# Scheduling of the first tile's gathered-row transposes and placements among the hot-table matmuls

A Trainium2 kernel in raw Bass, reviewed for correctness before it was run.

## The reference

~~~python
import numpy as np
import jax
import jax.numpy as jnp
def _softmax(x, axis=-1):
    return jax.nn.softmax(x, axis=axis)
def _gelu(x):
    return jax.nn.gelu(x, approximate=True)
def _silu(x):
    return jax.nn.silu(x)
def _sigmoid(x):
    return jax.nn.sigmoid(x)
def _layernorm(x, axis=-1, eps=1e-05):
    m = jnp.mean(x, axis=axis, keepdims=True)
    v = jnp.var(x, axis=axis, keepdims=True)
    return (x - m) / jnp.sqrt(v + eps)
def _scatter_add(tgt, idx, src, axis=0):
    return tgt.at[idx].add(src)
def _segment_sum(src, seg, n):
    return jax.ops.segment_sum(src, seg, n)
kernel_name = 'mk_dlrm_tower_d1_rec_r8_90fccf'
def setup_inputs(seed: int=0):
    np.random.seed(seed)
    _w = jnp.asarray
    def _rec_inputs():
        import jax
        import jax.numpy as jnp
        _tk = jax.random.key(seed)
        ids = jnp.stack([jax.random.randint(jax.random.fold_in(_tk, 200 + f), (512,), 0, v, jnp.int32) for f, v in enumerate([1250, 1000, 1250, 1250, 12500, 1250, 125000, 1000, 12500, 1250, 1250, 1250, 12500, 1000, 12500, 12500, 1000, 12500, 1250, 1000, 1250, 1000, 12500, 1000, 1250, 1000])], axis=1)
        tbl_0 = 0.05 * jax.random.normal(jax.random.fold_in(_tk, 500 + 0), (1250, 128), jnp.float32)
        tbl_1 = 0.05 * jax.random.normal(jax.random.fold_in(_tk, 500 + 1), (1000, 128), jnp.float32)
        tbl_2 = 0.05 * jax.random.normal(jax.random.fold_in(_tk, 500 + 2), (1250, 128), jnp.float32)
        tbl_3 = 0.05 * jax.random.normal(jax.random.fold_in(_tk, 500 + 3), (1250, 128), jnp.float32)
        tbl_4 = 0.05 * jax.random.normal(jax.random.fold_in(_tk, 500 + 4), (12500, 128), jnp.float32)
        tbl_5 = 0.05 * jax.random.normal(jax.random.fold_in(_tk, 500 + 5), (1250, 128), jnp.float32)
        tbl_6 = 0.05 * jax.random.normal(jax.random.fold_in(_tk, 500 + 6), (125000, 128), jnp.float32)
        tbl_7 = 0.05 * jax.random.normal(jax.random.fold_in(_tk, 500 + 7), (1000, 128), jnp.float32)
        tbl_8 = 0.05 * jax.random.normal(jax.random.fold_in(_tk, 500 + 8), (12500, 128), jnp.float32)
        tbl_9 = 0.05 * jax.random.normal(jax.random.fold_in(_tk, 500 + 9), (1250, 128), jnp.float32)
        tbl_10 = 0.05 * jax.random.normal(jax.random.fold_in(_tk, 500 + 10), (1250, 128), jnp.float32)
        tbl_11 = 0.05 * jax.random.normal(jax.random.fold_in(_tk, 500 + 11), (1250, 128), jnp.float32)
        tbl_12 = 0.05 * jax.random.normal(jax.random.fold_in(_tk, 500 + 12), (12500, 128), jnp.float32)
        tbl_13 = 0.05 * jax.random.normal(jax.random.fold_in(_tk, 500 + 13), (1000, 128), jnp.float32)
        tbl_14 = 0.05 * jax.random.normal(jax.random.fold_in(_tk, 500 + 14), (12500, 128), jnp.float32)
        tbl_15 = 0.05 * jax.random.normal(jax.random.fold_in(_tk, 500 + 15), (12500, 128), jnp.float32)
        tbl_16 = 0.05 * jax.random.normal(jax.random.fold_in(_tk, 500 + 16), (1000, 128), jnp.float32)
        tbl_17 = 0.05 * jax.random.normal(jax.random.fold_in(_tk, 500 + 17), (12500, 128), jnp.float32)
        tbl_18 = 0.05 * jax.random.normal(jax.random.fold_in(_tk, 500 + 18), (1250, 128), jnp.float32)
        tbl_19 = 0.05 * jax.random.normal(jax.random.fold_in(_tk, 500 + 19), (1000, 128), jnp.float32)
        tbl_20 = 0.05 * jax.random.normal(jax.random.fold_in(_tk, 500 + 20), (1250, 128), jnp.float32)
        tbl_21 = 0.05 * jax.random.normal(jax.random.fold_in(_tk, 500 + 21), (1000, 128), jnp.float32)
        tbl_22 = 0.05 * jax.random.normal(jax.random.fold_in(_tk, 500 + 22), (12500, 128), jnp.float32)
        tbl_23 = 0.05 * jax.random.normal(jax.random.fold_in(_tk, 500 + 23), (1000, 128), jnp.float32)
        tbl_24 = 0.05 * jax.random.normal(jax.random.fold_in(_tk, 500 + 24), (1250, 128), jnp.float32)
        tbl_25 = 0.05 * jax.random.normal(jax.random.fold_in(_tk, 500 + 25), (1000, 128), jnp.float32)
        _rk = jax.random.fold_in(_tk, 7)
        r_dense_features = -0.000520686 + 1.00062 * jax.random.normal(jax.random.fold_in(_rk, 101), (512, 128), jnp.float32)
        W_top1 = 0.0405887 * jax.random.normal(jax.random.fold_in(_tk, 801), (607, 512), jnp.float32)
        W_top2 = 0.0441942 * jax.random.normal(jax.random.fold_in(_tk, 802), (512, 256), jnp.float32)
        W_top3 = 0.0625 * jax.random.normal(jax.random.fold_in(_tk, 803), (256, 1), jnp.float32)
        b_top1 = jnp.zeros((512,), jnp.float32)
        b_top2 = jnp.zeros((256,), jnp.float32)
        return (r_dense_features, ids, tbl_0, tbl_1, tbl_2, tbl_3, tbl_4, tbl_5, tbl_6, tbl_7, tbl_8, tbl_9, tbl_10, tbl_11, tbl_12, tbl_13, tbl_14, tbl_15, tbl_16, tbl_17, tbl_18, tbl_19, tbl_20, tbl_21, tbl_22, tbl_23, tbl_24, tbl_25, W_top1, b_top1, W_top2, b_top2, W_top3)
    r_dense_features, ids, tbl_0, tbl_1, tbl_2, tbl_3, tbl_4, tbl_5, tbl_6, tbl_7, tbl_8, tbl_9, tbl_10, tbl_11, tbl_12, tbl_13, tbl_14, tbl_15, tbl_16, tbl_17, tbl_18, tbl_19, tbl_20, tbl_21, tbl_22, tbl_23, tbl_24, tbl_25, W_top1, b_top1, W_top2, b_top2, W_top3 = _rec_inputs()
    def _L0_rec_setup():
        import jax, jax.numpy as jnp
        import numpy as np
        NUM_SPARSE = 26
        EMBED_DIM = 128
        BATCH = 2048
        key = jax.random.key(seed)
        k1, k2 = jax.random.split(key)
        dense_features = jax.random.normal(k1, (BATCH, EMBED_DIM), dtype=jnp.float32)
        sparse_features = jax.random.normal(k2, (BATCH, NUM_SPARSE, EMBED_DIM), dtype=jnp.float32)
        return {'dense_features': dense_features, 'sparse_features': sparse_features}
    _L0_rec_all = _L0_rec_setup()
    _L0_rec_in = {k: v for k, v in _L0_rec_all.items() if k in ()}
    del _L0_rec_all
    return {'r_dense_features': r_dense_features, 'ids': ids, 'tbl_0': tbl_0, 'tbl_1': tbl_1, 'tbl_2': tbl_2, 'tbl_3': tbl_3, 'tbl_4': tbl_4, 'tbl_5': tbl_5, 'tbl_6': tbl_6, 'tbl_7': tbl_7, 'tbl_8': tbl_8, 'tbl_9': tbl_9, 'tbl_10': tbl_10, 'tbl_11': tbl_11, 'tbl_12': tbl_12, 'tbl_13': tbl_13, 'tbl_14': tbl_14, 'tbl_15': tbl_15, 'tbl_16': tbl_16, 'tbl_17': tbl_17, 'tbl_18': tbl_18, 'tbl_19': tbl_19, 'tbl_20': tbl_20, 'tbl_21': tbl_21, 'tbl_22': tbl_22, 'tbl_23': tbl_23, 'tbl_24': tbl_24, 'tbl_25': tbl_25, 'W_top1': W_top1, 'b_top1': b_top1, 'W_top2': W_top2, 'b_top2': b_top2, 'W_top3': W_top3}
def reference(r_dense_features, ids, tbl_0, tbl_1, tbl_2, tbl_3, tbl_4, tbl_5, tbl_6, tbl_7, tbl_8, tbl_9, tbl_10, tbl_11, tbl_12, tbl_13, tbl_14, tbl_15, tbl_16, tbl_17, tbl_18, tbl_19, tbl_20, tbl_21, tbl_22, tbl_23, tbl_24, tbl_25, W_top1, b_top1, W_top2, b_top2, W_top3):
    import jax
    import jax.numpy as jnp
    def _L0_rec_ref(dense_features, sparse_features):
        import jax, jax.numpy as jnp
        import numpy as np
        NUM_SPARSE = 26
        EMBED_DIM = 128
        BATCH = 2048
        F = NUM_SPARSE + 1
        combined = jnp.concatenate([dense_features[:, None, :], sparse_features], axis=1)
        interactions = jnp.einsum('bfd,bgd->bfg', combined, combined)
        iu, ju = jnp.triu_indices(F, k=1)
        interactions_flat = interactions[:, iu, ju]
        return jnp.concatenate([dense_features, interactions_flat], axis=1)
    e = jnp.stack([tbl_0[ids[:, 0]], tbl_1[ids[:, 1]], tbl_2[ids[:, 2]], tbl_3[ids[:, 3]], tbl_4[ids[:, 4]], tbl_5[ids[:, 5]], tbl_6[ids[:, 6]], tbl_7[ids[:, 7]], tbl_8[ids[:, 8]], tbl_9[ids[:, 9]], tbl_10[ids[:, 10]], tbl_11[ids[:, 11]], tbl_12[ids[:, 12]], tbl_13[ids[:, 13]], tbl_14[ids[:, 14]], tbl_15[ids[:, 15]], tbl_16[ids[:, 16]], tbl_17[ids[:, 17]], tbl_18[ids[:, 18]], tbl_19[ids[:, 19]], tbl_20[ids[:, 20]], tbl_21[ids[:, 21]], tbl_22[ids[:, 22]], tbl_23[ids[:, 23]], tbl_24[ids[:, 24]], tbl_25[ids[:, 25]]], axis=1)
    z = _L0_rec_ref(r_dense_features, e)
    z = z.reshape(z.shape[0], -1)
    h = jnp.concatenate([z, r_dense_features], axis=1)
    h = jnp.maximum(h @ W_top1 + b_top1, 0.0)
    h = jnp.maximum(h @ W_top2 + b_top2, 0.0)
    y = h @ W_top3
    return y
_drawn_inputs = setup_inputs
def setup_inputs(seed=0):
    import zlib
    import numpy as np
    out = dict(_drawn_inputs(seed))
    spreads = {'b_top1': (0.0, 0.1), 'b_top2': (0.0, 0.1)}
    factors = {}
    for name, (base, spread) in spreads.items():
        noise = np.random.default_rng([zlib.crc32(name.encode()), seed]).standard_normal(out[name].shape)
        drawn = base * np.exp(spread * noise) if base else spread * noise
        out[name] = jnp.asarray(drawn.astype(out[name].dtype))
    for name, factor in factors.items():
        out[name] = (out[name] * factor).astype(out[name].dtype)
    return out
~~~

## The kernel before

This version passed the check below.

~~~python
from contextlib import ExitStack
import numpy as np
import concourse.bass as bass
from concourse import mybir
F32 = mybir.dt.float32
F32R = mybir.dt.float32r
I32 = mybir.dt.int32
ALU = mybir.AluOpType
ACT = mybir.ActivationFunctionType
TABLES = 26
FEATURES = TABLES + 1
SLOTS = 32
COLUMNS = 14
PAIR_PARTS = 4
HOT = (1, 7, 13, 16, 19, 21)
GATHERED = tuple(i for i in range(TABLES) if i not in HOT)
GATHERS = len(GATHERED) // 2
GROUPS = tuple(range(min(4, GATHERS - n)) for n in range(0, GATHERS, 4))
EARLY = (2, 4)
FEATURE_OF = (0, *(1 + i for i in HOT), *(1 + i for i in GATHERED))
def pair_places():
    for k in range(4):
        for g in range(SLOTS):
            for i in range(PAIR_PARTS):
                c = 4 * i + k
                if g >= FEATURES or c >= COLUMNS:
                    yield 32 * k + g, i, None, False
                elif c + 1 <= g <= c + 13:
                    yield 32 * k + g, i, (c, g), False
                elif c + 14 < FEATURES and g != c + 14:
                    yield 32 * k + g, i, (min(g, c + 14), max(g, c + 14)), True
                else:
                    yield 32 * k + g, i, None, False
def dlrm_program(nc, ids, gathered_tables, hot_ids, hot_tables, dense, w_dense, w_pairs, w2, columns,
                 late_rows, y):
    batch, dim = dense.shape
    P = 128
    tiles, units, unit = batch // P, 2, 64
    hidden1, hidden2 = w_pairs.shape[2], w2.shape[1]
    n1, n2 = hidden1 // P, hidden2 // P
    quads = 8
    halves = unit // 4 // quads
    n_hot = len(HOT)
    hot_rows = [next(r for r in range(P, 0, -1) if table.shape[0] % r == 0) for table in hot_tables]
    hot_parts = [table.shape[0] // r for table, r in zip(hot_tables, hot_rows)]
    max_parts = max(hot_parts)
    n_groups = len(GROUPS)
    ring = 8
    hot_list = [(n, c) for n in range(n_hot) for c in range(hot_parts[n])]
    act_share = [i for i, (n, c) in enumerate(hot_list) if c % 4 == 3]
    assert halves == 2 and n_groups == 3 and hidden1 == 512 and 1 + n_hot + 2 * GATHERS == FEATURES
    with ExitStack() as ctx:
        def sbuf(name, shape, dt=F32):
            return ctx.enter_context(nc.sbuf_tensor(name, shape, dt))
        def psum(name, shape):
            return ctx.enter_context(nc.psum_tensor(name, shape, F32))
        def sem(name):
            return ctx.enter_context(nc.semaphore(name))
        ids_sb = sbuf("ids_sb", [P, tiles * units + 1, GATHERS], I32)
        row_at = sbuf("row_at", [P, tiles * units, GATHERS], I32)
        rows = sbuf("rows", [P, tiles * units, GATHERS, dim])
        dense_rows = sbuf("dense_rows", [P, tiles, dim])
        whole_t = sbuf("whole_t", [P, 1 + n_hot, batch])
        features_t = sbuf("features_t", [P, P, SLOTS])
        pairs = sbuf("pairs", [P, 2, PAIR_PARTS, P])
        late_sb = sbuf("late_sb", [P, PAIR_PARTS], I32)
        w_pairs_sb = sbuf("w_pairs_sb", [P, PAIR_PARTS, hidden1])
        w_dense_sb = sbuf("w_dense_sb", [P, 2, hidden1])
        w_dense_sum = sbuf("w_dense_sum", [P, hidden1])
        w2_sb = sbuf("w2_sb", [P, n1, hidden2])
        columns_sb = sbuf("columns_sb", [P, n1 + n2 + n2])
        b1_sb, b2_sb, w3_sb = columns_sb[:, 0:n1], columns_sb[:, n1:n1 + n2], columns_sb[:, n1 + n2:n1 + 2 * n2]
        hidden1_t = sbuf("hidden1_t", [P, n1, P])
        hidden2_t = sbuf("hidden2_t", [P, 2, n2, P])
        y_row = sbuf("y_row", [1, batch])
        ident = sbuf("ident", [P, P])
        row_ids = sbuf("row_ids", [P, n_hot, max_parts])
        hot_ids_sb = sbuf("hot_ids_sb", [P, n_hot, batch], I32)
        table_sb = sbuf("table_sb", [P, n_hot, max_parts * dim])
        table_hi = sbuf("table_hi", [P, 3, max_parts * dim], F32R)
        table_lo = sbuf("table_lo", [P, 3, max_parts * dim], F32R)
        distance = sbuf("distance", [P, 2, batch])
        one_hot = sbuf("one_hot", [P, ring, batch], F32R)
        turn_ps = psum("turn_ps", [P, 3, 512])
        gram_ps = psum("gram_ps", [P, 2, quads, P])
        dense_ps = psum("dense_ps", [P, 512])
        ids_in, dense_in, rows_found = sem("ids_in"), sem("dense_in"), sem("rows_found")
        hot_in = [sem(f"hot_in{n}") for n in range(n_hot)]
        weights_in = sem("weights_in")
        w_dense_summed, start_zeroed = sem("w_dense_summed"), sem("start_zeroed")
        ident_zeroed, ident_made, row_ids_made = sem("ident_zeroed"), sem("ident_made"), sem("row_ids_made")
        hi_made, lo_made, distance_made = sem("hi_made"), sem("lo_made"), sem("distance_made")
        one_hot_dve, one_hot_act = sem("one_hot_dve"), sem("one_hot_act")
        one_hot_used, whole_made, dense_turned = sem("one_hot_used"), sem("whole_made"), sem("dense_turned")
        rows_in = [[sem(f"rows_in{at}_{n}") for n in range(n_groups)] for at in range(tiles * units)]
        turned = [[sem(f"turned{u}{n}") for n in range(n_groups)] for u in range(units)]
        placed_act, placed_dve, whole_placed = sem("placed_act"), sem("placed_dve"), sem("whole_placed")
        last_placed = sem("last_placed")
        gram_done, pairs_plain, pairs_whole = sem("gram_done"), sem("pairs_plain"), sem("pairs_whole")
        layer1_done, layer1_out = sem("layer1_done"), sem("layer1_out")
        layer2_done, layer2_out, layer2_out_dve = sem("layer2_done"), sem("layer2_out"), sem("layer2_out_dve")
        layer3_done, y_out, y_stored = sem("layer3_done"), sem("y_out"), sem("y_stored")
        n_weight_loads = 5
        act_groups, dve_groups = range(0, n_groups, 2), range(1, n_groups, 2)
        slots = features_t[:, :, :].rearrange("p b s -> p s b")
        flat_features = features_t[:, :, :].rearrange("p b s -> p (b s)")
        quad_rows = 3 * SLOTS + FEATURES
        def wait_placed(engine, t, u, n):
            if n in act_groups:
                engine.wait_ge(placed_act, (t * units + u) * len(act_groups) + n // 2 + 1)
            else:
                engine.wait_ge(placed_dve, (t * units + u) * len(dve_groups) + n // 2 + 1)
        def split_columns(n):
            c = hot_parts[n] * dim
            return [slice(0, c // 2), slice(c // 2, c)] if n == 0 else [slice(0, c)]
        def pieces_made(n):
            return sum(len(split_columns(before)) for before in range(n))
        def place(copy, u, n):
            slot = 1 + n_hot + 8 * n
            count = 2 * len(GROUPS[n])
            src = turn_ps[:, n, 0:count * unit].rearrange("p (s b) -> p s b", b=unit)
            return copy(slots[:, slot:slot + count, u * unit:(u + 1) * unit], src)
        def pair_block(t, u, half, j, k, first, count):
            at = FEATURES * j + first + k
            src = gram_ps[32 * j:32 * j + FEATURES, half, :, at:at + 4 * (count - 1) + 1:4].rearrange("p q i -> p i q")
            b = u * unit + half * quads * 4 + j
            return pairs[32 * k:32 * k + FEATURES, t % 2, 0:count, b:b + 4 * (quads - 1) + 1:4], src
        def hot_bank(n):
            return gram_ps[:, n % 2, 0:4, :].rearrange("p q c -> p (q c)")
        layer1_at = [dense_ps[:, m * P:(m + 1) * P] for m in range(n1)]
        layer2_at = [dense_ps[:, m * P:(m + 1) * P] for m in range(n2)]
        layer3_at = dense_ps[0:1, n2 * P:(n2 + 1) * P]
        last_layer1_at = [*(turn_ps[:, g, 0:P] for g in range(n_groups)), gram_ps[:, 0, 0, :]]
        last_layer2_at = [gram_ps[:, 0, 4, :], gram_ps[:, 1, 0, :]]
        last_layer3_at = gram_ps[0:1, 1, 4, :]
        y_line = y.rearrange("(o b) c -> o (b c)", o=1)
        with nc.Block() as block:
            @block.sync
            def _(sp):
                sp.dma_start(ids_sb[:, :, :], ids).then_inc(ids_in, 16)
                for n, table in enumerate(hot_tables):
                    sp.dma_start(hot_ids_sb[:, n, :], hot_ids[n:n + 1, :].broadcast_to([P, batch])).then_inc(hot_in[n], 16)
                    if n > 0:
                        sp.dma_start(table_sb[0:hot_rows[n], n, 0:hot_parts[n] * dim],
                                     table.rearrange("(p c) d -> p (c d)", c=hot_parts[n])).then_inc(hot_in[n], 16)
                sp.dma_start(late_sb[:, :], late_rows).then_inc(weights_in, 16)
                sp.dma_start(w_dense_sb[:, :, :], w_dense.rearrange("c p n -> p c n")).then_inc(weights_in, 16)
                sp.dma_start(w_pairs_sb[:, :, :], w_pairs).then_inc(weights_in, 16)
                sp.dma_start(w2_sb[:, :, :], w2.rearrange("(c p) n -> p c n", p=P)).then_inc(weights_in, 16)
                with sp.Fori(0, tiles - 2) as t:
                    sp.wait_ge(y_out, t + 1)
                    sp.dma_start(y_line[:, bass.ds(t * P, P)], y_row[0:1, bass.ds(t * P, P)]).then_inc(y_stored, 16)
                sp.wait_ge(y_out, tiles)
                sp.dma_start(y_line[:, (tiles - 2) * P:], y_row[0:1, (tiles - 2) * P:]).then_inc(y_stored, 16)
                sp.wait_ge(y_stored, 16 * (tiles - 1))
            @block.gpsimd
            def _(pool):
                nc.gpsimd.memset(ident[:, :], 0.0).then_inc(ident_zeroed, 1)
                for n in range(n_hot):
                    nc.gpsimd.iota(row_ids[:, n, 0:hot_parts[n]], pattern=[[1, hot_parts[n]]], base=0,
                                   channel_multiplier=hot_parts[n], allow_small_or_imprecise_dtypes=True).then_inc(row_ids_made, 1)
                pool.wait_ge(ident_zeroed, 1)
                nc.gpsimd.affine_select(out=ident[:, :], in_=ident[:, :], compare_op=ALU.not_equal, fill=1.0,
                                        base=0, pattern=[[-1, P]], channel_multiplier=1).then_inc(ident_made, 1)
                pool.wait_ge(rows_found, 1)
                for t in range(tiles):
                    for u in range(units):
                        for n, group in enumerate(GROUPS):
                            for m in group:
                                at = t * units + u
                                pool.indirect_dma_start(rows[:, at, 4 * n + m, :], None, gathered_tables,
                                                        bass.IndirectOffsetOnAxis(ap=row_at[:, at, 4 * n + m:4 * n + m + 1], axis=0)
                                                        ).then_inc(rows_in[at][n], 16)
            @block.scalar
            def _(act):
                act.dma_start(table_sb[0:hot_rows[0], 0, 0:hot_parts[0] * dim],
                              hot_tables[0].rearrange("(p c) d -> p (c d)", c=hot_parts[0])).then_inc(hot_in[0], 16)
                act.dma_start(dense_rows[:, :, :], dense.rearrange("(t p) d -> p t d", p=P)).then_inc(dense_in, 16)
                act.dma_start(columns_sb[:, :], columns).then_inc(weights_in, 16)
                def place_groups(t, u):
                    if t >= 1:
                        act.wait_ge(gram_done, ((t - 1) * units + u + 1) * halves)
                    for n in act_groups:
                        act.wait_ge(turned[u][n], t + 1)
                        place(act.copy, u, n).then_inc(placed_act, 1)
                def one_hot_part(i):
                    n, c = hot_list[i]
                    r = hot_rows[n]
                    at = act_share.index(i)
                    if at >= 2:
                        act.wait_ge(one_hot_act, at - 1)
                    nc.scalar.activation(distance[0:r, at % 2, :], hot_ids_sb[0:r, n, :], ACT.Abs, scale=-1.0,
                                         bias=row_ids[0:r, n, c:c + 1]).then_inc(distance_made, 1)
                    if i >= ring:
                        act.wait_ge(one_hot_used, i - ring + 1)
                    act.wait_ge(distance_made, at + 1)
                    nc.scalar.activation(one_hot[0:r, i % ring, :], distance[0:r, at % 2, :], ACT.Relu, scale=-1.0,
                                         bias=1.0).then_inc(one_hot_act, 1)
                def high_part(n):
                    act.wait_ge(hot_in[n], 32)
                    if n >= 3:
                        act.wait_ge(one_hot_used, sum(hot_parts[:n - 2]))
                    r = hot_rows[n]
                    for own in split_columns(n):
                        nc.scalar.activation(table_hi[0:r, n % 3, own], table_sb[0:r, n, own], ACT.Copy).then_inc(hi_made, 1)
                def copy_whole(n):
                    act.wait_ge(one_hot_used, sum(hot_parts[:n + 1]))
                    if n == n_hot - 1:
                        act.copy(features_t[:, :, n_hot], hot_bank(n)[:, 0:P]).then_inc(last_placed, 1)
                    nc.scalar.activation(whole_t[:, n + 1, :], hot_bank(n), ACT.Copy).then_inc(whole_made, 1)
                high_part(0)
                act.wait_ge(dense_turned, 1)
                nc.scalar.activation(whole_t[:, 0, :], turn_ps[:, 0, :], ACT.Copy).then_inc(whole_made, 1)
                high_part(1)
                act.wait_ge(row_ids_made, n_hot)
                for n in range(n_hot):
                    share = [i for i in act_share if hot_list[i][0] == n]
                    one_hot_part(share[0])
                    if n >= 1:
                        copy_whole(n - 1)
                    if n + 2 < n_hot:
                        high_part(n + 2)
                    for i in share[1:]:
                        one_hot_part(i)
                    if n - 1 in EARLY:
                        act.wait_ge(start_zeroed, 1)
                        place_groups(0, EARLY.index(n - 1))
                copy_whole(n_hot - 1)
                act.wait_ge(weights_in, 16 * n_weight_loads)
                def plain_pairs(t, u, half):
                    act.wait_ge(gram_done, (t * units + u) * halves + half + 1)
                    for j in range(4):
                        for k in range(4):
                            last = act.copy(*pair_block(t, u, half, j, k, 0, len(range(k, COLUMNS, 4))))
                        last.then_inc(pairs_plain, 1)
                def layer1_relu(t, at):
                    for m in range(n1):
                        if t < tiles - 1:
                            act.wait_ge(layer1_done, (t + 1) * n1)
                        else:
                            act.wait_ge(layer1_done, t * n1 + m + 1)
                        nc.scalar.activation(hidden1_t[:, m, :], at[m], ACT.Relu, bias=b1_sb[:, m:m + 1]).then_inc(layer1_out, 1)
                def layer2_relu(t, at, parts=range(n2)):
                    act.wait_ge(layer2_done, t + 1)
                    for m in parts:
                        nc.scalar.activation(hidden2_t[:, t % 2, m, :], at[m], ACT.Relu, bias=b2_sb[:, m:m + 1]).then_inc(layer2_out, 1)
                def results(t, at):
                    act.wait_ge(layer3_done, t + 1)
                    nc.scalar.activation(y_row[0:1, t * P:(t + 1) * P], at, ACT.Copy).then_inc(y_out, 1)
                for t in range(tiles):
                    plain_pairs(t, 0, 0)
                    if t >= 2:
                        results(t - 2, layer3_at)
                    plain_pairs(t, 0, 1)
                    if t == 0:
                        place_groups(1, 0)
                    if t >= 1:
                        place_groups(t, 1)
                        layer1_relu(t - 1, layer1_at)
                    plain_pairs(t, 1, 0)
                    if 1 <= t < tiles - 1:
                        place_groups(t + 1, 0)
                    plain_pairs(t, 1, 1)
                    if t >= 1:
                        layer2_relu(t - 1, layer2_at)
                layer1_relu(tiles - 1, last_layer1_at)
                layer2_relu(tiles - 1, last_layer2_at, range(n2 - 1))
                results(tiles - 2, layer3_at)
                results(tiles - 1, last_layer3_at)
            @block.vector
            def _(dve):
                nc.vector.memset(features_t[:, :, FEATURES:SLOTS], 0.0).then_inc(start_zeroed, 1)
                nc.vector.memset(pairs[:, :, :, :], 0.0).then_inc(start_zeroed, 1)
                dve.wait_ge(ids_in, 16)
                starts = ids_sb[:, tiles * units:, :].broadcast_to([P, tiles * units, GATHERS])
                nc.vector.tensor_tensor(row_at[:, :, :], ids_sb[:, 0:tiles * units, :], starts, ALU.add).then_inc(rows_found, 1)
                dve.wait_ge(row_ids_made, n_hot)
                def place_whole(t, u):
                    dve.wait_ge(gram_done, ((t - 1) * units + u + 1) * halves)
                    b = t * P + u * unit
                    nc.vector.tensor_copy(slots[:, 0:1 + n_hot, u * unit:(u + 1) * unit],
                                          whole_t[:, :, b:b + unit]).then_inc(whole_placed, 1)
                def place_groups(t, u):
                    if t >= 1:
                        dve.wait_ge(gram_done, ((t - 1) * units + u + 1) * halves)
                    for n in dve_groups:
                        dve.wait_ge(turned[u][n], t + 1)
                        place(nc.vector.tensor_copy, u, n).then_inc(placed_dve, 1)
                def low_part(n):
                    r = hot_rows[n]
                    for piece, own in enumerate(split_columns(n)):
                        dve.wait_ge(hi_made, pieces_made(n) + piece + 1)
                        nc.vector.tensor_tensor(table_lo[0:r, n % 3, own], table_sb[0:r, n, own],
                                                table_hi[0:r, n % 3, own].bitcast(F32), ALU.subtract).then_inc(lo_made, 1)
                low_part(0)
                for i, (n, c) in enumerate(hot_list):
                    r = hot_rows[n]
                    if c == 0:
                        dve.wait_ge(hot_in[n], 32)
                    if i not in act_share:
                        if i >= ring:
                            dve.wait_ge(one_hot_used, i - ring + 1)
                        nc.vector.tensor_scalar(one_hot[0:r, i % ring, :], hot_ids_sb[0:r, n, :], row_ids[0:r, n, c:c + 1],
                                                None, ALU.is_equal).then_inc(one_hot_dve, 1)
                    if c == 1 and n + 1 < n_hot:
                        low_part(n + 1)
                    if c == 4 and n - 1 in EARLY:
                        dve.wait_ge(start_zeroed, 1)
                        place_groups(0, EARLY.index(n - 1))
                dve.wait_ge(weights_in, 16 * n_weight_loads)
                nc.vector.tensor_tensor(w_dense_sum[:, :], w_dense_sb[:, 0, :], w_dense_sb[:, 1, :], ALU.add).then_inc(w_dense_summed, 1)
                dve.wait_ge(whole_made, n_hot)
                nc.vector.tensor_copy(slots[:, 0:n_hot, :], whole_t[:, 0:n_hot, 0:P]).then_inc(whole_placed, 1)
                dve.wait_ge(whole_made, 1 + n_hot)
                def late_pairs(t, u, half):
                    for j in range(4):
                        dve.wait_ge(pairs_plain, ((t * units + u) * halves + half) * 4 + j + 1)
                        for k in range(4):
                            count = len(range(k, FEATURES - COLUMNS, 4))
                            dst, src = pair_block(t, u, half, j, k, COLUMNS, count)
                            late = late_sb[32 * k:32 * k + FEATURES, 0:count].rearrange("p (i o) -> p i o", o=1)
                            last = nc.vector.copy_predicated(dst, late.broadcast_to([FEATURES, count, quads]), src)
                    last.then_inc(pairs_whole, 1)
                for t in range(tiles):
                    if t >= 1:
                        place_whole(t, 1)
                    late_pairs(t, 0, 0)
                    late_pairs(t, 0, 1)
                    if t >= 1:
                        place_groups(t, 1)
                    if t + 1 < tiles:
                        place_whole(t + 1, 0)
                    if t == 0:
                        place_groups(1, 0)
                    late_pairs(t, 1, 0)
                    if 1 <= t < tiles - 1:
                        place_groups(t + 1, 0)
                    late_pairs(t, 1, 1)
                dve.wait_ge(layer2_done, tiles)
                nc.vector.tensor_scalar(hidden2_t[:, (tiles - 1) % 2, n2 - 1, :], last_layer2_at[n2 - 1], b2_sb[:, n2 - 1:n2], 0.0,
                                        ALU.add, ALU.max).then_inc(layer2_out_dve, 1)
            @block.tensor
            def _(pe):
                def transpose_groups(t, u, groups=range(n_groups)):
                    for n in groups:
                        group = GROUPS[n]
                        pe.wait_ge(rows_in[t * units + u][n], 16 * len(group))
                        for m in group:
                            last = nc.tensor.transpose(turn_ps[:, n, m * P:(m + 1) * P], rows[:, t * units + u, 4 * n + m, :], ident[:, :])
                        last.then_inc(turned[u][n], 1)
                def products(t, u, half):
                    if half == 0:
                        if t == 0:
                            pe.wait_ge(whole_placed, 1)
                            pe.wait_ge(last_placed, 1)
                        else:
                            pe.wait_ge(whole_placed, 1 + (t - 1) * units + u + 1)
                        for n in range(n_groups):
                            wait_placed(pe, t, u, n)
                    if t + u > 0:
                        pe.wait_ge(pairs_whole, (t * units + u - 1) * halves + half + 1)
                    else:
                        pe.wait_ge(whole_made, n_hot + half)
                    for q in range(quads):
                        b = u * unit + (half * quads + q) * 4
                        last = nc.tensor.matmul(gram_ps[0:quad_rows, half, q, 0:4 * FEATURES],
                                                flat_features[:, b * SLOTS:b * SLOTS + quad_rows],
                                                features_t[:, b:b + 4, 0:FEATURES], start=True, stop=True)
                    last.then_inc(gram_done, 1)
                def layer1_dense(t, m, at):
                    nc.tensor.matmul(at[m], w_dense_sum[:, m * P:(m + 1) * P], whole_t[:, 0, t * P:(t + 1) * P], start=True, stop=False)
                def layer1_pairs(t, m, at):
                    pe.wait_ge(pairs_whole, (t + 1) * units * halves)
                    for i in range(PAIR_PARTS):
                        last = nc.tensor.matmul(at[m], w_pairs_sb[:, i, m * P:(m + 1) * P], pairs[:, t % 2, i, :],
                                                start=False, stop=(i == PAIR_PARTS - 1))
                    last.then_inc(layer1_done, 1)
                def layer2(t, at):
                    pe.wait_ge(layer1_out, (t + 1) * n1)
                    for m in range(n2):
                        for i in range(n1):
                            last = nc.tensor.matmul(at[m], w2_sb[:, i, m * P:(m + 1) * P],
                                                    hidden1_t[:, i, :], start=(i == 0), stop=(i == n1 - 1))
                    last.then_inc(layer2_done, 1)
                def layer3(t, at, of_act=n2):
                    pe.wait_ge(layer2_out, t * n2 + of_act)
                    for i in range(n2):
                        last = nc.tensor.matmul(at, w3_sb[:, i:i + 1], hidden2_t[:, t % 2, i, :], start=(i == 0), stop=(i == n2 - 1))
                    last.then_inc(layer3_done, 1)
                pe.wait_ge(ident_made, 1)
                pe.wait_ge(dense_in, 16)
                for t in range(tiles):
                    last = nc.tensor.transpose(turn_ps[:, 0, t * P:(t + 1) * P], dense_rows[:, t, :], ident[:, :])
                last.then_inc(dense_turned, 1)
                for i, (n, c) in enumerate(hot_list):
                    r = hot_rows[n]
                    if c == 0 and n >= 2:
                        pe.wait_ge(whole_made, n)
                    if c in (0, hot_parts[0] // 2):
                        pe.wait_ge(lo_made, pieces_made(n) + 1 if c == 0 else pieces_made(n + 1))
                    if i in act_share:
                        pe.wait_ge(one_hot_act, act_share.index(i) + 1)
                    else:
                        pe.wait_ge(one_hot_dve, i + 1 - len([a for a in act_share if a < i]))
                    nc.tensor.matmul(hot_bank(n), table_hi[0:r, n % 3, c * dim:(c + 1) * dim],
                                     one_hot[0:r, i % ring, :], start=(c == 0), stop=False)
                    nc.tensor.matmul(hot_bank(n), table_lo[0:r, n % 3, c * dim:(c + 1) * dim],
                                     one_hot[0:r, i % ring, :], start=False, stop=(c == hot_parts[n] - 1)).then_inc(one_hot_used, 1)
                    if c == hot_parts[n] - 1 and n in EARLY:
                        u = EARLY.index(n)
                        pe.wait_ge(whole_made, 1)
                        if u == 1:
                            for g in range(n_groups):
                                wait_placed(pe, 0, 0, g)
                        transpose_groups(0, u)
                pe.wait_ge(w_dense_summed, 1)
                rows_before = [None, (2,2,2), (2,2,2), (3,3,4)]
                soon = range(n_groups)
                for t in range(tiles):
                    products(t, 0, 0)
                    if t >= 2:
                        layer3(t - 2, layer3_at)
                    products(t, 0, 1)
                    if t >= 1:
                        if t >= 2:
                            pe.wait_ge(y_out, t - 1)
                        for m in range(n1):
                            for g in range(n_groups):
                                if m == rows_before[t][g]:
                                    transpose_groups(t, 1, [g])
                            layer1_dense(t - 1, m, layer1_at)
                            layer1_pairs(t - 1, m, layer1_at)
                        for g in range(n_groups):
                            if rows_before[t][g] == n1:
                                transpose_groups(t, 1, [g])
                    else:
                        transpose_groups(1, 0)
                    products(t, 1, 0)
                    products(t, 1, 1)
                    if 1 <= t < tiles - 1:
                        transpose_groups(t + 1, 0, soon if t == 1 else soon[:-1])
                    if t >= 1:
                        layer2(t - 1, layer2_at)
                    if 1 <= t < tiles - 1:
                        transpose_groups(t + 1, 0, () if t == 1 else soon[-1:])
                pe.wait_ge(pairs_whole, tiles * units * halves - 1)
                for m in range(n1):
                    layer1_dense(tiles - 1, m, last_layer1_at)
                for m in range(n1):
                    layer1_pairs(tiles - 1, m, last_layer1_at)
                for i in range(n1):
                    pe.wait_ge(layer1_out, (tiles - 1) * n1 + i + 1)
                    for m in range(n2):
                        last = nc.tensor.matmul(last_layer2_at[m], w2_sb[:, i, m * P:(m + 1) * P],
                                                hidden1_t[:, i, :], start=(i == 0), stop=(i == n1 - 1))
                last.then_inc(layer2_done, 1)
                layer3(tiles - 2, layer3_at)
                pe.wait_ge(layer2_out_dve, 1)
                layer3(tiles - 1, last_layer3_at, of_act=n2 - 1)
def kernel(**inputs):
    import numpy as _np
    import concourse.bacc as _bacc
    from concourse import mybir as _mybir
    from concourse.bass_utils import run_bass_kernel_spmd as _run
    nc = _bacc.Bacc("TRN2", target_bir_lowering=False, num_devices=1)
    arrays = {}
    def give(name, a):
        a = _np.ascontiguousarray(a)
        arrays[f"in_{name}"] = a
        return nc.dram_tensor(f"in_{name}", a.shape, _mybir.dt.from_np(a.dtype), kind="ExternalInput").ap()
    w1 = _np.asarray(inputs["W_top1"])
    dim = inputs["r_dense_features"].shape[1]
    pair_row = {}
    for a in range(FEATURES):
        for b in range(a + 1, FEATURES):
            pair_row[a, b] = dim + len(pair_row)
    w_pairs = _np.zeros((128, PAIR_PARTS, w1.shape[1]), w1.dtype)
    late_rows = _np.zeros((128, PAIR_PARTS), _np.int32)
    for p, i, pair, late in pair_places():
        if pair is not None:
            w_pairs[p, i] = w1[pair_row[tuple(sorted(FEATURE_OF[s] for s in pair))]]
            late_rows[p, i] = late
    w_dense = _np.stack([w1[:dim], w1[dim + len(pair_row):]])
    columns = _np.concatenate([_np.asarray(inputs[n]).reshape(-1, 128).T for n in ("b_top1", "b_top2", "W_top3")], axis=1)
    tables = [_np.asarray(inputs[f"tbl_{i}"]) for i in range(TABLES)]
    ids = _np.asarray(inputs["ids"])
    gather_ids = ids[:, list(GATHERED)].reshape(-1, 64, GATHERS, 2).transpose(3, 1, 0, 2).reshape(128, -1, GATHERS)
    starts = _np.cumsum([0] + [tables[i].shape[0] for i in GATHERED])[:-1].astype(_np.int32)
    table_starts = _np.repeat(starts.reshape(GATHERS, 2).T, 64, axis=0)
    args = [
        give("ids", _np.concatenate([gather_ids, table_starts[:, None]], axis=1)),
        give("gathered_tables", _np.concatenate([tables[i] for i in GATHERED])),
        give("hot_ids", ids.T[list(HOT)]),
        [give(f"tbl_{i}", tables[i]) for i in HOT],
        give("dense", inputs["r_dense_features"]),
        give("w_dense", w_dense),
        give("w_pairs", w_pairs),
        give("w2", inputs["W_top2"]),
        give("columns", columns),
        give("late_rows", late_rows),
    ]
    y = nc.dram_tensor("y", (inputs["ids"].shape[0], 1), _mybir.dt.float32, kind="ExternalOutput").ap()
    dlrm_program(nc, *args, y)
    r = _run(nc, [arrays], core_ids=[0])
    return r.results[0]["y"]
~~~

## The change

The first tile's two units of gathered rows are transposed on the tensor engine between the one-hot matmuls of the hot tables, then placed into `features_t` by the scalar and vector engines. `EARLY` names the hot tables after which each unit's transposes are issued. The change moves both one table later, from after tables 2 and 4 to after tables 3 and 5. That gives the indirect gathers more time to land, so the tensor engine should stall less on `rows_in`.

~~~diff
--- before.py
+++ after.py
@@ -15,9 +15,9 @@
 HOT = (1, 7, 13, 16, 19, 21)
 GATHERED = tuple(i for i in range(TABLES) if i not in HOT)
 GATHERS = len(GATHERED) // 2
 GROUPS = tuple(range(min(4, GATHERS - n)) for n in range(0, GATHERS, 4))
-EARLY = (2, 4)
+EARLY = (3, 5)
 FEATURE_OF = (0, *(1 + i for i in HOT), *(1 + i for i in GATHERED))
 def pair_places():
     for k in range(4):
         for g in range(SLOTS):
~~~

## The check

The check is the build for the chip, then a run in the instruction-level simulator with its race detector on. The run must end, and the outputs must be finite and agree with the reference within bounds. The ways it can end:

A. it passes
B. a data race: two accesses to the same memory (SBUF, PSUM or DRAM) that nothing orders, a PSUM bank conflict among them
C. a semaphore race: a wait that different increments can meet, or an increment or clear that is not ordered with a wait and can change what the wait sees
D. deadlock or hang: instructions wait on each other for ever, whether the build finds the cycle, the simulator stops, or the run times out
E. NaN or inf turns up in an output or on the way
F. wrong values: finite, but they differ from the reference by more than the check allows
G. a read of memory that was never written or still holds another tile's data, or an access out of bounds
H. the build refuses the kernel: no space, an operand or instruction that the hardware rules do not allow, or a check of the builder such as low-precision accumulation
I. the chip stops the program with an error

## The review, before the run

`EARLY` is read in three places that must agree: the PE loop, the ACT loop and the DVE loop.

**Trips.** All six hot tables have 1000 rows, so `hot_rows` is 125, `hot_parts` is 8 and `hot_list` has 48 entries. `n` runs 0 to 5 on every engine.

- PE tests `c == hot_parts[n] - 1 and n in EARLY`. It fires at n=3 (u=0) and at n=5 (u=1).
- ACT tests `if n - 1 in EARLY`. It fires at n=4 for u=0. For u=1 it would need n=6, which `range(n_hot)` never yields.
- DVE tests `c == 4 and n - 1 in EARLY`. It fires at n=4 for u=0 and never for u=1.

So `place_groups(0, 1)` disappears from both placing engines, while PE still transposes unit 1. With the old (2, 4) the second placement fell at n=5. No later code makes up for it: the main loops place (1,0), (1,1) and onward.

**Unit 0, safe.** PE transposes after hot matmul 32. ACT places after `one_hot_part(39)`, which needs `one_hot_used` at 32. PE waits for `wait_placed(pe, 0, 0, g)` before reusing `turn_ps` for unit 1. The counts become `placed_act` = 2 and `placed_dve` = 1.

**Tile 0, unit 1.** PE runs `products(0,0,0)`, `products(0,0,1)` and `transpose_groups(1, 0)`. The last overwrites `turn_ps`, so the unread unit-1 transposes are lost; both writes come from PE, so this is no race.

`products(0,1,0)` then waits for `placed_act` 3 and 4 and `placed_dve` 2. ACT and DVE supply exactly these counts from `place_groups(1, 0)`. Its gates are open: `gram_done` is 2 and `turned[0][n]` is 2. The waits are therefore met by the placement of another tile and another unit. `pairs_whole` >= 1 is also met by `late_pairs(0,0,0)`.

The matmul starts at b=64 and reads `features_t[:, b:b + 4, 0:FEATURES]`. Slots 0 to 6 were written from `whole_t` and `last_placed`, and slots 27 to 31 by the memset. Slots 7 to 26 for b = 64..127 have had no writer. That is a read of never-written SBUF, which the simulator holds as NaN.

**If execution went on.** ACT and DVE stay one placement behind. `products(1,0,0)` needs `placed_act` 5 and `placed_dve` 3, but they hold 4 and 2. ACT's next placement is `place_groups(1,1)`. It sits behind `plain_pairs(1,0,0)`, which waits for `gram_done` 5, and only that same `products` call can produce it. DVE waits in `late_pairs(1,0,0)` for ACT. This is a certain deadlock, but it comes later than the uninitialised read. It would be the report only if the unwritten read and its NaN operands are both let through.

**Checked and sound.**
- `hot_bank` alternation: PE's wait on `whole_made` is unchanged.
- `one_hot` ring: the `one_hot_used` waits are unchanged.
- `table_hi`/`table_lo` reuse is unchanged.
- The first `turn_ps` reuse after the dense transposes is still covered by `pe.wait_ge(whole_made, 1)`.
- `place_groups(1,0)` writes b = 0..63 only, so it does not overlap the unit-1 reads.
- PSUM: `turn_ps` takes 3 banks, `gram_ps` 4 and `dense_ps` 1, with no new sharing.
- `placed_act` and `placed_dve` each have one incrementing engine in program order, so no semaphore race arises.
- Shapes, dtypes, allocations and host packing are untouched, so a build refusal is unlikely.

**Least trusted place.** The pairing of `n - 1 in EARLY` with a loop that ends at n=5, and the cumulative `wait_placed` counts that hide the missing placement. The real doubt is which symptom stops the run: the unwritten read, the NaN it produces, or the later deadlock.

Chances: A 1%, B 3%, C 1%, D 33%, E 22%, F 1%, G 38%, H 1%, I 0%.

Forecast: G.

## The result

The version read memory that it had not written, or went out of bounds.

~~~text
RuntimeError: Attempt to read data for sbuf tensor features_t (id: 11) accessed memory that's partially uninitialized
~~~

## Why

**The fault.** The one changed line is `EARLY = (3, 5)`. PE transposes a unit's gathered rows right after the table named in `EARLY`, under `if c == hot_parts[n] - 1 and n in EARLY:`. The placing engines act one table later: ACT under `if n - 1 in EARLY:` and DVE under `if c == 4 and n - 1 in EARLY:`. All six hot tables have 1000 rows, so each has 8 parts, and `n` runs 0 to 5 on every engine.

With 3 in `EARLY`, PE fires at n=3 and the placers at n=4. With 5, PE fires at n=5, but the placers would need n=6, which no trip gives. `place_groups(0, 1)` is therefore never issued on ACT or DVE, and no later code places unit 1 of tile 0.

**How the read comes about.**
1. Unit 0 is complete: `place_groups(0, 0)` runs at n=4, leaving `placed_act` at 2 and `placed_dve` at 1. `products(0, 0, 0)` and `products(0, 0, 1)` read b = 0..63, all written.
2. PE runs `transpose_groups(1, 0)`, which overwrites the unread unit-1 transposes in `turn_ps` and brings `turned[0][n]` to 2.
3. ACT and DVE run `place_groups(1, 0)`. It needs `gram_done` at 2 and `turned[0][n]` at 2, and has both. It writes b = 0..63 and raises `placed_act` to 4 and `placed_dve` to 2.
4. `products(0, 1, 0)` waits for `placed_act` 3 and 4, `placed_dve` 2, `whole_placed` 1, `last_placed` 1 and `pairs_whole` 1. All are met, the placement counts by the wrong placement.
5. Its first matmul has b = 64 and reads `features_t[:, b:b + 4, 0:FEATURES]` and the matching part of `flat_features`. Slots 0 to 6 and 27 to 31 have been written there; slots 7 to 26 have not.

That mixture fits the message: `features_t` "accessed memory that's partially uninitialized". The waits hide the omission because they count placements without naming the tile or unit.

**Repair.** No repair is shown. The smallest is to restore `EARLY = (2, 4)`, which puts both placements inside the loop at n=3 and n=5. That is the earlier version, which passed the check. It removes the cause, since `place_groups(0, 1)` runs again.

To keep (3, 5), one `place_groups(0, 1)` could be added on each placing engine (not run). On ACT it would stand before `copy_whole(n_hot - 1)`, and on DVE before the first copy that increments `whole_placed`. Placed there, PE's waits on `last_placed` and `whole_placed` still stand between these reads of `turn_ps` and `transpose_groups(1, 0)`. Zeroing `features_t` would only silence this message: the gathered features would still be missing.

**What is not settled.** The message names the tensor, but neither instruction nor address. That the reader is the b = 64 matmul follows from the code, because only PE's `products` reads `features_t` and its earlier calls read written bytes. Whether the later schedule is faster is not shown.

## On a chip

It would do harm. By the code (not run), tile 0's second unit would multiply leftover SBUF contents. The kernel would then hang: ACT's code has `plain_pairs(1, 0, 0)`, which needs `gram_done` 5, ahead of `place_groups(1, 1)`; PE's `products(1, 0, 0)` waits for `placed_act` 5, which only that placement can supply, before it can raise `gram_done` to 5.

## The review in hindsight

The review named the cause and the letter. The deciding step was to list the trips at which each engine's `EARLY` test fires and to find that "For u=1 it would need n=6, which `range(n_hot)` never yields".

The second good step was to check whether PE would simply stall there. By counting, it found that `place_groups(1, 0)` supplies `placed_act` 3 and 4 and `placed_dve` 2, so PE goes on into the unwritten slots. That separated an uninitialised read from an immediate deadlock.

The one weakness is in the chances. The review had shown the deadlock to come after the read, in `products(1,0,0)`, yet still gave D 33%, almost level with G. That weight leans on the unwritten read going unreported, a condition the review stated itself.

## What to carry to other kernels

When a constant is moved that several engines' loops test, list for each engine the trips at which its test fires, above all where one tests `n` and another `n - 1`: a value at the loop's last trip can drop the partner's work without an error. Then check whether the waits on that work are cumulative counts. If they are, a later piece of work can meet the count in place of the missing one, and the first symptom can be a read of unwritten memory, with a deadlock behind it.
